# A change to a kernel

A Trainium2 kernel in raw Bass. Each change is traced through the code before it is run; then its result is given, and at the end why.

## The inputs

The reference program's inputs, by name, type and shape:

~~~text
L0_attn_x: float32 [8, 256, 128]
L0_attn_Wq: float32 [128, 128]
L0_attn_Wk: float32 [128, 128]
L0_attn_Wv: float32 [128, 128]
L0_attn_Wo: float32 [128, 128]
L0_attn_lq1: float32 [8]
L0_attn_lk1: float32 [8]
L0_attn_lq2: float32 [8]
L0_attn_lk2: float32 [8]
L0_ffn_Wr: float32 [128, 8]
L0_ffn_br: float32 [8]
L0_ffn_W1: float32 [8, 128, 512]
L0_ffn_b1: float32 [8, 512]
L0_ffn_g1: float32 [8, 512]
L0_ffn_be1: float32 [8, 512]
L0_ffn_W2: float32 [8, 512, 128]
L0_ffn_b2: float32 [8, 128]
L0_ffn_g2: float32 [8, 128]
L0_ffn_be2: float32 [8, 128]
~~~

## The kernel

This version passes the check below. Parts that the changes do not touch are left out, as marked.

~~~python
from contextlib import ExitStack
import math
import concourse.bass as bass
from concourse import mybir
F32 = mybir.dt.float32
BF16 = mybir.dt.bfloat16
I32 = mybir.dt.int32
U32 = mybir.dt.uint32
ALU = mybir.AluOpType
ACT = mybir.ActivationFunctionType
X = mybir.AxisListType.X
P = 128
BATCH, SEQ, DIM = 8, 256, 128
TOK = BATCH * SEQ
TT = TOK // P
# ... lines 16 to 21 stand in the diff
VD = DIM // HEADS
SLOTS, MAXSLOT = 8, 6
LAMBDA_INIT = 0.8 - 0.6 * math.exp(-0.3 * 6)
GUARD = 2.0 ** 60
A_STEPS, B_STEPS, D_STEPS = 10, 5, 5
PACK = 8
def experts(eng, eid, n, count):
    v = eng.value_load(eid[0:1, bass.ds(n, 1)], min_val=0, max_val=NE ** PACK - 1)
    return [(v >> (3 * k)) & (NE - 1) for k in range(count)]
class Steps:
    def __init__(self, eng, sem):
        self.eng, self.sem, self.n = eng, sem, 0
    def __call__(self, ins):
        ins.then_inc(self.sem, 1)
        self.n += 1
        self.eng.wait_ge(self.sem, self.n)
class LoopSteps:
    def __init__(self, eng, sem):
        self.eng, self.sem, self.base, self.n = eng, sem, 0, 0
    def start(self, base):
        self.base, self.n = base, 0
    def __call__(self, ins):
        ins.then_inc(self.sem, 1)
        self.n += 1
        self.eng.wait_ge(self.sem, self.base + self.n)
def build(nc, x, Wq, Wk, Wv, Wo, lq1, lk1, lq2, lk2, Wr, br, W1, b1, g1, be1, W2, b2, g2, be2, out, stages=("f1", "at", "f2")):
    with ExitStack() as ctx:
        def sb(name, shape, dt=F32):
# ... lines 50 to 59 stand in the diff
        xn = sb("xn", [P, TT, DIM])
        w1s = sb("w1s", [P, NE * FF])
        w2s = sb("w2s", [P, NE, FC, DIM])
        w2c = sb("w2c", [P, NE * FC * DIM])
        wrs = sb("wrs", [P, NE])
        rows = sb("rows", [96, P])
        cols = sb("cols", [P, 96])
# ... lines 67 to 73 stand in the diff
        b1p = sb("b1p", [3, NE * FF], BF16)
        ident = sb("ident", [P, P])
        ones = sb("ones", [P, P])
        mean_w = sb("mean_w", [P, P])
        ones16 = sb("ones16", [P, P], BF16)
        before = sb("before", [P, P], BF16)
        eps_c = sb("eps_c", [P, 1])
# ... lines 81 to 88 left out
        mv = sb("mv", [P, TT, 2])
# ... lines 90 to 94 left out
        oh = sb("oh", [P, TOPK, TT, NE])
        m12 = sb("m12", [P, TOPK, TT])
        mw = sb("mw", [P, TT])
        picked = sb("picked", [P, TT, NE], BF16)
        gate = sb("gate", [P, TOPK, TT])
        gden = sb("gden", [P, TT])
# ... lines 101 to 104 left out
        tri = sb("tri", [P, NE, NE])
        rank = sb("rank", [P, TT, NE])
        posf = sb("posf", [P, TOPK * TT])
        posi = sb("posi", [P, TOPK * TT], I32)
# ... lines 109 to 115 stand in the diff
        slot_f = sb("slot_f", [P, 40])
        slot_i = sb("slot_i", [P, 40], U32)
        slot_u = sb("slot_u", [P, 40], U32)
        dest_f = sb("dest_f", [P, 40])
        dest_u = sb("dest_u", [P, 40], U32)
        ecmp = sb("ecmp", [1, 48, NE])
        eidf = sb("eidf", [1, 48])
# ... lines 123 to 142 stand in the diff
        s_ld_w = sem("s_ld_w")
        s_ld_w2 = sem("s_ld_w2")
        s_ld_w1 = sem("s_ld_w1")
        s_bc = sem("s_bc")
        s_ld_a = sem("s_ld_a")
        s_lam = sem("s_lam")
        s_const = sem("s_const")
        s_pool = sem("s_pool")
        s_dve = sem("s_dve")
        s_cols = sem("s_cols")
        s_colc = sem("s_colc")
        s_b1 = sem("s_b1")
        s_b1d = sem("s_b1d")
        s_w2g = sem("s_w2g")
        s_mean = sem("s_mean")
# ... lines 158 to 163 stand in the diff
        mask_k = sb("mask_k", [P, P], BF16)
        neg_half = sb("neg_half", [P, 32])
        wrow = sb("wrow", [P, 4, DIM])
        wqkvo = sb("wqkvo", [P, 4, DIM])
# ... lines 168 to 171 left out
        neg_lam = sb("neg_lam", [P, 1])
        ast = sb("ast", [P, 2, 6])
        amv = sb("amv", [P, 2, 2])
        ave = sb("ave", [P, 2])
# ... lines 176 to 189 stand in the diff
        mx = sb("mx", [P, 2 * SUB])
        mpart = sb("mpart", [P, 2, P], BF16)
        prob = sb("prob", [P, 2, 2, 3 * P])
        rsum = sb("rsum", [P, 2, SUB])
        ow = sb("ow", [P, 2, SUB, VD])
        od = sb("od", [P, 2, HEADS, VD])
        osq = sb("osq", [P, 2, HEADS, VD])
        oms = sb("oms", [P, 2 * HEADS])
        orr = sb("orr", [P, 2 * HEADS])
        vnew = sb("vnew", [P, 2, DIM])
        oT = sb("oT", [P, 2 * P])
# ... lines 201 to 217 stand in the diff
                    sp.wait_ge(S[f"yld{b % 2}"], b // 2 * 32)
                for k in range(TOPK):
                    sp.dma_start(yk[:, k, 2 * b:2 * b + 2, :], rows_k[:, k, 2 * b:2 * b + 2, :]).then_inc(S[f"yld{b % 2}"], 16)
            if last:
                for b in range(BATCH):
                    sp.wait_ge(S["comb"], 2 * b + 2)
                    sp.dma_start(out[b].rearrange("(u p) d -> p u d", p=P), xs[:, 2 * b:2 * b + 2, :]).then_inc(s_out, 16)
        def moe_gpsimd(pool, S):
            pool.wait_ge(S["xnst"], 16)
            pool.wait_ge(S["slot"], 1)
            def gather(n, u):
# ... lines 229 to 250 stand in the diff
                act.wait_ge(S["xnTp"], g + 1)
                if g:
                    act.wait_ge(S["lgp"], g)
# ... lines 254 to 299 stand in the diff
                pe.wait_ge(S["xn"], 4 * g + 4)
                if g >= 2:
                    pe.wait_ge(S["xnTc"], g - 1)
                for j in range(4):
                    last = pe.transpose(bank[g % 2][:, j * P:(j + 1) * P], xn[:, 4 * g + j, :], ident[:])
                last.then_inc(S["xnTp"], 1)
                pe.wait_ge(S["xnTc"], g + 1)
# ... lines 307 to 309 left out
                last.then_inc(S["lgp"], 1)
            pe.wait_ge(S["picked"], 1)
# ... lines 312 to 318 left out
            for t in range(TT):
                last = pe.matmul(bank[4][:, 0:NE], ones16[:], picked[:, t, :], start=(t == 0), stop=(t == TT - 1))
            last.then_inc(S["rankp"], 1)
            for c in range(TOPK * TT):
                if c % 8 == 0:
                    pe.wait_ge(S["oh"], c // 8 + 1)
                last = pe.matmul(bank[5][:, 0:80], oh_lo[:, c, :], oh_hi[:, c, :, :], start=(c == 0), stop=(c == TOPK * TT - 1))
            last.then_inc(S["slotp"], 1)
            pe.wait_ge(S["eid"], 1)
# ... lines 328 to 382 stand in the diff
            for t in range(TT):
                dve.bn_stats(stats[:, t, :], xs[:, t, :]).then_inc(S["lstep"], 1)
            for t in range(TT):
                dve.wait_ge(S["lstep"], t + 1)
                dve.bn_aggr(mv[:, t, :], stats[:, t, :]).then_inc(S["mv"], 1)
            dve.wait_ge(S["sd"], 1)
            step(dve.reciprocal(rstd[:], sdev[:]))
            for t in range(TT):
                dve.tensor_scalar(xn[:, t, :], xs[:, t, :], mv[:, t, 0:1], rstd[:, t:t + 1],
                                  ALU.subtract, ALU.mult).then_inc(S["xn"], 1)
            dve.wait_ge(S["lgp"], 4)
# ... lines 394 to 405 left out
            dve.tensor_tensor(picked[:], oh[:, 0], oh[:, 1], ALU.add).then_inc(S["picked"], 1)
            dve.tensor_tensor(mw[:], m12[:, 1, :], m12[:, 0, :], ALU.subtract).then_inc(S["top"], 1)
            dve.wait_ge(S["rankp"], 1)
# ... lines 409 to 423 left out
            for q in range(4):
# ... lines 425 to 431 left out
                dve.tensor_scalar(oh_hi[:, c, 1, :], oh_hi[:, c, 1, :], row_id[:], None, ALU.mult).then_inc(S["oh"], 1)
# ... lines 433 to 443 left out
            ins.then_inc(S["eid"], 1)
            dve.wait_ge(S["slotp"], 1)
            step(dve.tensor_copy(slot_t[:], bank[5][:, 40:80]))
            step(dve.scalar_tensor_tensor(slot_f[:], bank[5][:, 0:40], float(P), slot_t[:], ALU.mult, ALU.add))
            step(dve.tensor_scalar(slot_i[:], slot_f[:], float(TOK - 1), None, ALU.add))
            dve.tensor_scalar(slot_u[:], slot_i[:], TOK - 1, None, ALU.bitwise_and).then_inc(S["slot"], 1)
            step(dve.scalar_tensor_tensor(dest_f[:], slot_f[:], 0.0, spare[:], ALU.is_equal, ALU.mult))
            dve.tensor_tensor(dest_u[:], dest_f[:], slot_f[:], ALU.add).then_inc(S["dest"], 1)
# ... lines 452 to 515 stand in the diff
                for t in (2 * b, 2 * b + 1):
                    if k:
                        dve.wait_ge(S["pcomb"], t + 1)
                    dve.scalar_tensor_tensor(xs[:, t, :], yk[:, k, t, :], gate[:, k, t:t + 1], xs[:, t, :], ALU.mult, ALU.add
                                             ).then_inc(S["comb" if k else "pcomb"], 1)
        def turns(eng, turn):
            for t in range(3):
                turn(t, t % 2)
            with eng.Fori(0, (BATCH - 3) // 2) as i:
                for u in range(2):
                    turn(i * 2 + (3 + u), (3 + u) % 2)
            for t in range(BATCH - 1, BATCH + 3):
                turn(t, t % 2)
        def stages_of(t):
# ... lines 530 to 535 stand in the diff
                hold_pool(S["pcomb"], b * 2 + 1)
                pool.tensor_tensor(ysum[:], y[:, 0], y[:, 1], ALU.add).then_inc(S["pcomb"], 1)
                hold_pool(S["pcomb"], b * 2 + 2)
                x2 = xs[:, bass.ds(b * 2, 2), :]
                pool.tensor_tensor(x2, x2, ysum[:], ALU.add).then_inc(S["comb"], 1)
            def hold_pool(semaphore, n):
                pool.wait_ge(semaphore, n)
                pool.tensor_tensor(gpad[:, 1:2], eps_c[0:1, :], eps_c[0:1, :], ALU.add)
            def turn(t, par):
# ... lines 545 to 548 left out
                if D_:
                    pool.wait_ge(A["msq"], t - 2)
                    pool.tensor_tensor(orr[:], oms[:], neg_half[:, 0:2 * HEADS], ALU.pow).then_inc(A["rms"], 1)
# ... lines 552 to 555 left out
        def att_scalar(act):
# ... lines 557 to 559 left out
            act.copy(wqkvo[:, 1:3], bank[7][:, P:3 * P].rearrange("p (a b) -> p a b", a=2)).then_inc(A["wTc"], 1)
            act.wait_ge(A["lam"], 1)
            act.activation(lam_e[:], lam_s[:], ACT.Exp).then_inc(A["lame"], 1)
            def turn(t, par):
# ... lines 564 to 569 left out
                def expo(g):
                    act.wait_ge(A["st"], c * 8 + g + 1)
# ... lines 572 to 581 left out
                if C_:
                    act.wait_ge(A["mTp"], c + 1)
                    act.copy(mxT[:], bank[1][:, 0:3 * P // 2].bitcast(BF16)).then_inc(A["mTc"], 1)
# ... lines 585 to 591 left out
                if A_:
                    act.wait_ge(A["xTp"], t + 1)
                    act.copy(axT[:], bank[1][:, 0:2 * P]).then_inc(A["xTc"], 1)
# ... lines 595 to 597 left out
                if A_:
                    for u in range(2):
# ... lines 600 to 603 left out
                        act.copy(qk[:, :, u, :], o[:, 0:2 * DIM].rearrange("p (a b) -> p a b", a=2)).then_inc(A["qkv"], 1)
                        act.copy(vnew[:, u, :], o[:, 2 * DIM:3 * DIM]).then_inc(A["vc"], 1)
# ... lines 606 to 609 left out
                if D_:
                    act.wait_ge(A["oTp"], d + 1)
                    act.copy(oT[:], bank[1][:, 0:2 * P]).then_inc(A["oTc"], 1)
                if C_:
                    expo(6)
                    expo(7)
                if A_:
                    turned(kT, bank[2][:], "k", 0, t, par)
            turns(act, turn)
        def att_tensor(pe):
            pe.wait_ge(s_ld_a, 80)
            for j in range(4):
                last = pe.transpose(bank[7][:, j * P:(j + 1) * P], wrow[:, j, :], ident[:])
            last.then_inc(A["wT"], 1)
            pe.wait_ge(A["wTc"], 1)
            def turn8(src, u, dst):
                for hp in range(HEADS):
# ... lines 627 to 629 left out
            def turn(t, par):
# ... lines 631 to 664 left out
                def values(g):
# ... lines 666 to 669 left out
                    at = dict(tile_position=(0, 32 * (g % 4)))
# ... lines 671 to 738 left out
        def att_vector(dve, step):
            dve.wait_ge(s_ld_a, 80)
            step(dve.tensor_tensor(lam_p[:], lam_in[:, 0:4:2, :], lam_in[:, 1:4:2, :], ALU.mult))
            dve.tensor_reduce(lam_s[:], lam_p[:], X, ALU.add).then_inc(A["lam"], 1)
# ... lines 743 to 747 left out
            def statistics(a):
                for u in range(2):
                    dve.bn_stats(ast[:, u, :], xs[:, bass.ds(a * 2 + u, 1), :]).then_inc(A["astep"], 1)
                    a_step.n += 1
                dve.wait_ge(A["astep"], a_step.base + a_step.n)
                dve.memset(hold[:, 0:1], 0.0)
                for u in range(2):
                    dve.bn_aggr(amv[:, u, :], ast[:, u, :]).then_inc(A["astep"], 1)
                    a_step.n += 1
                dve.wait_ge(A["astep"], a_step.base + a_step.n)
                dve.tensor_scalar(ave[:], amv[:, :, 1], EPS, None, ALU.add).then_inc(A["var"], 1)
            def norm(a):
                dve.wait_ge(A["rs"], a + 1)
                for u in range(2):
# ... lines 762 to 768 stand in the diff
                    a_step(dve.tensor_scalar(qk2, qk2, GUARD, -GUARD, ALU.min, ALU.max))
                a_step(dve.tensor_copy(part[:, j], qk2))
                if j < 2:
                    a_step(dve.tensor_tensor(qk2, qk2, part[:, j], ALU.subtract))
            def pieces(a):
                if not (isinstance(a, int) and a == 0):
# ... lines 775 to 802 left out
            def weigh(d):
# ... lines 804 to 808 left out
                second = rsum[:].rearrange("p u (j s g) -> p (u j) s g", s=2, g=4)[:, :, 1, :]
# ... lines 810 to 836 left out
                    dve.wait_ge(sems["f1"]["comb"], t + 1)
# ... lines 838 to 874 left out
                    assert b_step.n == B_STEPS, b_step.n
                if D_:
                    assert d_step.n == D_STEPS, d_step.n
# ... lines 878 to 884 stand in the diff
            step(dve.tensor_tensor(b1lo[:], b1lo[:], b1hi[:, 1, :], ALU.subtract))
            dve.tensor_copy(b1hi[:, 2, :], b1lo[:]).then_inc(s_b1, 1)
            w2cv = w2c[:].rearrange("p (a c d) -> p a c d", a=NE, c=FC)
            dve.wait_ge(s_b2m, 1)
            for h in range(2):
                step(dve.tensor_copy(b2p[:, 512 * h:512 * h + 512], bank[6 + h][:]))
            dve.sem_inc(s_b2c, 1)
# ... lines 892 to 901 left out
        def weights_tensor(pe):
            pe.wait_ge(s_colc, 1)
            pe.wait_ge(s_ld_w2, 16)
            for h in range(2):
                for a in range(4):
                    e = 4 * h + a
                    o = bank[6 + h][:, a * DIM:(a + 1) * DIM]
                    for c in range(FC):
                        j = 32 + e * FC + c
# ... lines 911 to 916 stand in the diff
                for c in range(FC):
                    last = pe.matmul(bank[1 + h][:].rearrange("p (a d) -> p a d", d=DIM), mean_w[:],
                                     w2cv[:, 4 * h:4 * h + 4, c, :], start=(c == 0), stop=(c == FC - 1))
# ... lines 920 to 924 left out
        def _(sp):
            sp.dma_start(xs[:], x.rearrange("b (u p) d -> p (b u) d", p=P)).then_inc(s_ld_x, 16)
            sp.dma_start(wrs[:], Wr).then_inc(s_ld_w, 16)
            sp.dma_start(rows[0:32, :], g1.rearrange("a (c p) -> (a c) p", p=P)).then_inc(s_ld_w, 16)
            sp.dma_start(rows[32:64, :], be1.rearrange("a (c p) -> (a c) p", p=P)).then_inc(s_ld_w, 16)
# ... lines 930 to 935 stand in the diff
                sp.dma_start(wrow[:, j, :], w).then_inc(s_ld_a, 16)
            sp.wait_ge(s_b1, 1)
            for j in range(3):
                sp.dma_start(b1p[j:j + 1, :], b1hi[:, j, :]).then_inc(s_b1d, 16)
            for k in sems:
                moe_sync(sp, sems[k], k == list(sems)[-1])
            sp.wait_ge(s_out, 16 * BATCH)
        @block.gpsimd
        def _(pool):
            st = Steps(pool, s_pool)
            st(pool.memset(ones[:], 1.0))
            pool.affine_select(out=ident[:], in_=ones[:], compare_op=ALU.is_equal, fill=0.0, base=0,
                               pattern=[[-1, P]], channel_multiplier=1).then_inc(s_const, 1)
            pool.memset(mean_w[:], 1.0 / FF).then_inc(s_const, 1)
            pool.memset(eps_c[:], EPS).then_inc(s_const, 1)
            st(pool.memset(ones16[:], 1.0))
            pool.affine_select(out=before[:], in_=ones16[:], compare_op=ALU.is_gt, fill=0.0, base=0,
                               pattern=[[1, P]], channel_multiplier=-1).then_inc(s_const, 1)
            st(pool.memset(e_lt[:], 1.0))
            pool.affine_select(out=e_lt[:], in_=e_lt[:], compare_op=ALU.is_gt, fill=0.0, base=0,
                               pattern=[[1, NE], [-1, NE]], channel_multiplier=0).then_inc(s_const, 1)
            io = dict(channel_multiplier=0, allow_small_or_imprecise_dtypes=True)
            pool.iota(first_w[:], pattern=[[-1, NE]], base=NE, **io).then_inc(s_const, 1)
            pool.iota(lo_iota[:], pattern=[[1, P]], base=0, **io).then_inc(s_const, 1)
            pool.iota(tile_iota[:], pattern=[[1, 48]], base=0, **io).then_inc(s_const, 1)
            pool.iota(tcol[:], pattern=[[TT, TOPK], [1, TT]], base=0, **io).then_inc(s_const, 1)
            pool.iota(spare[:], pattern=[[P, 40]], base=1 + TOPK * TOK, channel_multiplier=1, allow_small_or_imprecise_dtypes=True).then_inc(s_const, 1)
            pool.iota(row_id[:], pattern=[[0, 1]], base=1, channel_multiplier=1, allow_small_or_imprecise_dtypes=True).then_inc(s_const, 1)
# ... lines 964 to 966 left out
            pool.affine_select(out=mask_k[:], in_=mask_q[:], compare_op=ALU.is_ge, fill=-BIG, base=0,
                               pattern=[[1, P]], channel_multiplier=-1).then_inc(s_const, 1)
            pool.wait_ge(s_const, 12)
            pool.affine_select(out=mask_q[:], in_=mask_q[:], compare_op=ALU.is_ge, fill=-BIG, base=0,
                               pattern=[[-1, P]], channel_multiplier=1).then_inc(s_const, 1)
# ... lines 972 to 976 left out
            st(pool.affine_select(out=sel2[:], in_=sel2[:], compare_op=ALU.is_ge, fill=0.0, base=0,
                                  pattern=[[-64, 2], [-3, HEADS]], channel_multiplier=1))
            st(pool.affine_select(out=sel2[:], in_=sel2[:], compare_op=ALU.is_ge, fill=0.0, base=2,
                                  pattern=[[64, 2], [3, HEADS]], channel_multiplier=-1))
            pool.tensor_tensor(sel[:], sel2[:, 0, :], sel2[:, 1, :], ALU.add).then_inc(s_const, 1)
            st(pool.memset(vaug[:], 0.0))
            pool.memset(vaug[:, :, :, :, VD:VD + 1], 1.0).then_inc(s_const, 1)
# ... lines 984 to 991 stand in the diff
            for h in range(2):
                pool.tensor_tensor(w2c[:].rearrange("p (a d) -> p a d", d=DIM)[:, 16 * h:16 * h + 16, :],
                                  w2s[:, 4 * h:4 * h + 4].rearrange("p a c d -> p (a c) d"),
# ... lines 995 to 1000 stand in the diff
            att_gpsimd(pool, sems["f1"])
            moe_gpsimd(pool, sems["f2"])
        @block.scalar
# ... lines 1004 to 1013 stand in the diff
                att_tensor(pe) if k == "at" else moe_tensor(pe, sems[k], n == 0)
        @block.vector
        def _(dve):
# ... lines 1017 to 1019 left out
            moe_vector(dve, sems["f1"], step, True)
            att_vector(dve, step)
            moe_vector(dve, sems["f2"], step, False)
            for b in range(BATCH):
                combine_vector(dve, sems["f2"], b)
# ... lines 1025 to 1028 left out
def kernel(**inputs):
# ... lines 1030 to 1035 left out
    for name in _INS:
        a = _np.ascontiguousarray(inputs[name])
        arrays[f"in_{name}_dram"] = a
        args.append(nc.dram_tensor(f"in_{name}_dram", a.shape, _mybir.dt.from_np(a.dtype), kind="ExternalInput").ap())
    args.append(nc.dram_tensor("out_0_dram", (BATCH, SEQ, DIM), F32, kind="ExternalOutput").ap())
# ... lines 1041 to 1043 left out
~~~

## The check

Each version is built for the chip and then run in the instruction-level simulator with its race detector on. The run must end, and the outputs must be finite and agree with the reference within bounds. A version can fail by a data race, a semaphore race, a deadlock, NaN or inf, wrong values, a read of memory that it has not written, or a refusal by the build. The simulator fills memory that was never written with NaN and refuses most reads of bytes that still belong to an earlier tile.

## Change 1, to the kernel above

~~~diff
--- before.py
+++ after.py
@@ -16,6 +16,7 @@
 NE, TOPK, FF = 8, 2, 512
 FC = FF // P
 SLOT_TILES = TOPK * TOK // P + NE - 1
+PAIRS = (SLOT_TILES + 1) // 2
 EPS = 1e-5
 BIG = 3.0e38
 HEADS, HD, SUB = 8, 8, 16
@@ -50,10 +51,9 @@
             return ctx.enter_context(nc.sbuf_tensor(name, shape, dt))
         def sem(name):
             return ctx.enter_context(nc.semaphore(name))
-        bank = [ctx.enter_context(nc.psum_tensor(f"bank{i}", [P, 512], F32)) for i in range(3)]
-        quad = ctx.enter_context(nc.psum_tensor("quad", [P, 4, 512], F32))
-        bank += [quad[:, i, :] for i in range(4)]
-        bank.append(ctx.enter_context(nc.psum_tensor("bank7", [P, 512], F32)))
+        banks = ctx.enter_context(nc.psum_tensor("bank", [P, 8, 512], F32))
+        bank = [banks[:, i, :] for i in range(8)]
+        quad = banks[:, 3:7, :]
         xn_dram = nc.dram_tensor("xn_scratch", [TOK, DIM], F32).ap()
         y_dram = nc.dram_tensor("y_scratch", [1 + TOPK * TOK + 40 * P, DIM], F32).ap()
         xs = sb("xs", [P, TT, DIM])
@@ -67,7 +67,14 @@
         b2row = sb("b2row", [1, NE * DIM])
         b2p = sb("b2p", [P, NE * DIM])
         g2b = sb("g2b", [P, NE * DIM])
-        be2b = sb("be2b", [P, NE * DIM])
+        be2r = sb("be2r", [NE, DIM])
+        be2p = sb("be2p", [P, DIM])
+        rep8 = sb("rep8", [NE, P])
+        own_t = sb("own_t", [P, TT])
+        be2x = sb("be2x", [P, TT, DIM])
+        gmix = sb("gmix", [P, TOPK, TT, NE])
+        gsum = sb("gsum", [P, TT * NE])
+        gsT = sb("gsT", [P, P])
         brb = sb("brb", [P, NE])
         b1lo = sb("b1lo", [32, P])
         b1hi = sb("b1hi", [32, 3, P], BF16)
@@ -109,7 +116,8 @@
         hi_i = sb("hi_i", [P, TOPK * TT], I32)
         hi_f = sb("hi_f", [P, TOPK * TT])
         lo_f = sb("lo_f", [P, TOPK * TT])
-        oh_lo = sb("oh_lo", [P, TOPK * TT, P], BF16)
+        wide16 = sb("wide16", [P, 2 * HEADS * 2 * P], BF16)
+        oh_lo = wide16[:].rearrange("p (a e) -> p a e", e=P)
         oh_hi = sb("oh_hi", [P, TOPK * TT, 2, 40], BF16)
         tcol = sb("tcol", [P, TOPK * TT])
         slot_t = sb("slot_t", [P, 40])
@@ -123,20 +131,21 @@
         epk = sb("epk", [1, 2, 40])
         eid = sb("eid", [1, 40], I32)
         xg = sb("xg", [P, 4, DIM])
-        xT = sb("xT", [P, 2, P])
-        hh = sb("hh", [P, 2, FF])
-        hT = sb("hT", [P, 2, FF])
-        st1 = sb("st1", [P, 2, 6])
-        mv1 = sb("mv1", [P, 2, 2])
-        sd1 = sb("sd1", [P, 2, 1])
-        r1 = sb("r1", [P, 2, 1])
-        yy = sb("yy", [P, 2, DIM])
-        st2 = sb("st2", [P, 2, 6])
-        mv2 = sb("mv2", [P, 2, 2])
-        sd2 = sb("sd2", [P, 2, 1])
-        r2 = sb("r2", [P, 2, 1])
-        yz = sb("yz", [P, 2, DIM])
-        yo = sb("yo", [P, 2, DIM])
+        xT = sb("xT", [P, 2, 2, P])
+        wide32 = sb("wide32", [P, 2 * 2 * FF])
+        hh = wide32[:].rearrange("p (u j f) -> p u j f", u=2, j=2)
+        hT = sb("hT", [P, 2, 2, FF])
+        st1 = sb("st1", [P, 2, 2, 6])
+        mv1 = sb("mv1", [P, 2, 2, 2])
+        sd1 = sb("sd1", [P, 2, 2])
+        r1 = sb("r1", [P, 2, 2])
+        yy = sb("yy", [P, 2, 2, DIM])
+        st2 = sb("st2", [P, 2, 2, 6])
+        mv2 = sb("mv2", [P, 2, 2, 2])
+        sd2 = sb("sd2", [P, 2, 2])
+        r2 = sb("r2", [P, 2, 2])
+        yz = sb("yz", [P, 2, 2, DIM])
+        yo = sb("yo", [P, 2, 2, DIM])
         yk = sb("yk", [P, TOPK, TT, DIM])
         ysum = sb("ysum", [P, 2, DIM])
         s_ld_x = sem("s_ld_x")
@@ -158,6 +167,9 @@
         s_w2c = sem("s_w2c")
         s_b2m = sem("s_b2m")
         s_b2c = sem("s_b2c")
+        s_be2m = sem("s_be2m")
+        s_be2c = sem("s_be2c")
+        s_be2x = sem("s_be2x")
         s_out = sem("s_out")
         ident16 = sb("ident16", [P, P], BF16)
         mask_q = sb("mask_q", [P, P], BF16)
@@ -176,14 +188,14 @@
         ars = sb("ars", [P, 2])
         axn = sb("axn", [P, 2, DIM])
         axT = sb("axT", [P, 2 * P])
-        qk = sb("qk", [P, 2, 2, DIM])
-        part = sb("part", [P, 3, 2, 2 * DIM], BF16)
+        qk = hT[:, 0, 0, :].rearrange("p (a u d) -> p a u d", a=2, u=2)
+        part = hT[:, 1].bitcast(BF16).rearrange("p j f -> p (j f)")[:, 0:3 * 4 * DIM].rearrange("p (j w e) -> p j w e", j=3, w=2)
         q6 = sb("q6", [P, 2 * SUB, SLOTS, HD], BF16)
         k6 = sb("k6", [P, 2 * SUB, SLOTS, HD], BF16)
         vaug = sb("vaug", [P, 2, 2, HEADS, 32])
         oTs = sb("oTs", [P, 2, 2, 2 * P])
-        kT = sb("kT", [P, 2, HEADS, 2 * P], BF16)
-        qT = sb("qT", [P, 2, HEADS, 2 * P], BF16)
+        kT = wide16[:].rearrange("p (u g e) -> p u g e", u=2, g=HEADS)
+        qT = wide32[:].bitcast(BF16).rearrange("p (u g e) -> p u g e", u=2, g=HEADS)
         mxT = sb("mxT", [P, 3 * P], BF16)
         sel = sb("sel", [P, HEADS], BF16)
         sel2 = sb("sel2", [P, 2, HEADS])
@@ -201,17 +213,17 @@
         a_names = ("wT wTc lam lame var rs xn xTp xTc proj qkv vc kcopy kTp kTc qTp qTc s smax mparts mTp mTc "
                    "st prob o oTv ot ow msq rms onorm oTp oTc res x2 vaug astep bstep dstep").split()
         A = {n: sem(f"at_{n}") for n in a_names}
-        names = ("mv sd xn xnst xnTp xnTc lgp top gexp gate picked rankp oh slotp slot eid "
+        names = ("mv sd xn xnst xnTp xnTc lgp top gexp picked rankp oh slotp slot eid "
                  "xg0 xg1 xg2 xg3 xTp xTc h relu bn mv1 sq1 hTp hTc A ya mv2 sq2 yz yf yst0 yst1 "
-                 "dest yld0 yld1 pcomb comb lstep").split()
+                 "dest yld0 yld1 pcomb comb lstep gsum gTp gTc be2 be2a").split()
         sems = {k: {n: sem(f"{k}_{n}") for n in names} for k in stages if k != "at"}
         block = ctx.enter_context(nc.Block())
         NCONST = 17
         def moe_sync(sp, S, last):
             sp.wait_ge(S["xn"], TT)
             sp.dma_start(xn_dram.rearrange("(t p) d -> p t d", p=P), xn[:]).then_inc(S["xnst"], 16)
-            sp.wait_ge(S["yst0"], 16 * ((SLOT_TILES + 1) // 2))
-            sp.wait_ge(S["yst1"], 16 * (SLOT_TILES // 2))
+            sp.wait_ge(S["yst0"], 16 * PAIRS)
+            sp.wait_ge(S["yst1"], 16 * (SLOT_TILES - PAIRS))
             rows_k = y_dram[1:1 + TOPK * TOK, :].rearrange("(k t p) d -> p k t d", k=TOPK, p=P)
             for b in range(BATCH):
                 if b >= 2:
@@ -229,22 +241,25 @@
                 pool.indirect_dma_start(out=xg[:, u, :], out_offset=None, in_=xn_dram,
                                         in_offset=bass.IndirectOffsetOnAxis(ap=slot_u[:, n:n + 1], axis=0)
                                         ).then_inc(S[f"xg{u}"], 16)
-            def store(n, u):
-                pool.wait_ge(S["yf"], n + 1)
-                pool.indirect_dma_start(out=y_dram, out_offset=bass.IndirectOffsetOnAxis(ap=dest_u[:, n:n + 1], axis=0),
-                                        in_=yo[:, u, :], in_offset=None).then_inc(S[f"yst{u}"], 16)
+            def store(p, j):
+                pool.wait_ge(S["yf"], p + 1)
+                pool.indirect_dma_start(out=y_dram, out_offset=bass.IndirectOffsetOnAxis(ap=dest_u[:, 2 * p + j:2 * p + j + 1], axis=0),
+                                        in_=yo[:, p % 2, j, :], in_offset=None).then_inc(S[f"yst{p % 2}"], 16)
+            tiles = [range(min(2, SLOT_TILES - 2 * p)) for p in range(PAIRS)]
             for n in range(4):
                 gather(n, n)
             pool.wait_ge(S["dest"], 1)
-            for n in range(SLOT_TILES):
-                if n + 4 < SLOT_TILES:
-                    pool.wait_ge(S["xTp"], n + 1)
-                    gather(n + 4, n % 4)
-                if n >= 2:
-                    store(n - 2, n % 2)
-            store(SLOT_TILES - 2, 1)
-            store(SLOT_TILES - 1, 0)
-        def moe_scalar(act, S):
+            for p in range(PAIRS):
+                if p + 2 < PAIRS:
+                    pool.wait_ge(S["xTp"], p + 1)
+                    for j in tiles[p + 2]:
+                        gather(2 * p + 4 + j, 2 * (p % 2) + j)
+                if p >= 1:
+                    for j in tiles[p - 1]:
+                        store(p - 1, j)
+            for j in tiles[PAIRS - 1]:
+                store(PAIRS - 1, j)
+        def moe_scalar(act, S, first):
             act.wait_ge(S["mv"], TT)
             act.activation(sdev[:], mv[:, :, 1], ACT.Sqrt, bias=eps_c[:]).then_inc(S["sd"], 1)
             for g in range(4):
@@ -254,46 +269,62 @@
                 act.copy(xnT[:], bank[g % 2][:].rearrange("p (a b) -> p a b", a=4)).then_inc(S["xnTc"], 1)
             act.wait_ge(S["top"], 1)
             act.activation(gden[:], mw[:], ACT.Exp).then_inc(S["gexp"], 1)
-            def copy_xT(m, u):
+            if first:
+                act.wait_ge(s_be2m, 1)
+                act.copy(be2p[:], bank[0][:, 0:DIM]).then_inc(s_be2c, 1)
+            act.wait_ge(S["gTp"], 1)
+            act.copy(gsT[:], bank[6][:, 0:P]).then_inc(S["gTc"], 1)
+            def copy_xT(m, u, k=2):
                 act.wait_ge(S["xTp"], m + 1)
                 if not (isinstance(m, int) and m < 2):
                     act.wait_ge(S["h"], m - 1)
-                act.copy(xT[:, u, :], bank[0][:, 0:P]).then_inc(S["xTc"], 1)
-            def relu(m, u):
+                act.copy(xT[:, u, 0:k, :], bank[0][:, 0:k * P].rearrange("p (j e) -> p j e", j=k)).then_inc(S["xTc"], 1)
+            def relu(m, u, k=2):
                 act.wait_ge(S["h"], m + 1)
                 if not (isinstance(m, int) and m < 2):
                     act.wait_ge(S["hTp"], m - 1)
                     act.wait_ge(S["bn"], m - 1)
-                act.activation(hh[:, u, :], bank[1 + u][:], ACT.Relu).then_inc(S["relu"], 1)
-            def sqrt1(m, u):
+                act.activation(hh[:, u, 0:k, :], banks[:, 1 + 2 * u:1 + 2 * u + k, :], ACT.Relu).then_inc(S["relu"], 1)
+            def sqrt1(m, u, k=2):
                 act.wait_ge(S["mv1"], m + 1)
-                act.activation(sd1[:, u, :], mv1[:, u, 1:2], ACT.Sqrt, bias=eps_c[:]).then_inc(S["sq1"], 1)
-            def sqrt2(m, u):
+                act.activation(sd1[:, u, 0:k], mv1[:, u, 0:k, 1], ACT.Sqrt, bias=eps_c[:]).then_inc(S["sq1"], 1)
+            def sqrt2(m, u, k=2):
                 act.wait_ge(S["mv2"], m + 1)
-                act.activation(sd2[:, u, :], mv2[:, u, 1:2], ACT.Sqrt, bias=eps_c[:]).then_inc(S["sq2"], 1)
-            def body(n, u, do_x=True, do_h=True, lag=True):
+                act.activation(sd2[:, u, 0:k], mv2[:, u, 0:k, 1], ACT.Sqrt, bias=eps_c[:]).then_inc(S["sq2"], 1)
+            def finish(m, u, k=2):
+                act.wait_ge(S["yz"], m + 1)
+                if not (isinstance(m, int) and m < 2):
+                    act.wait_ge(S[f"yst{u}"], (m - u) * 16)
+                for j in range(k):
+                    last = act.activation(yo[:, u, j, :], yz[:, u, j, :], ACT.Copy, scale=r2[:, u, j:j + 1])
+                last.then_inc(S["yf"], 1)
+            def body(n, u, kx=2, kh=2, k=2, lag=True):
                 act.wait_ge(S["hTp"], n + 1)
                 if not (isinstance(n, int) and n < 2):
                     act.wait_ge(S["A"], n - 1)
-                act.copy(hT[:, u, :], bank[3 + u][:]).then_inc(S["hTc"], 1)
-                if do_x:
-                    copy_xT(n + 2, u)
-                sqrt1(n, u)
-                if do_h:
-                    relu(n + 1, 1 - u)
+                act.copy(hT[:, u, 0:k, :], banks[:, 5:5 + k, :]).then_inc(S["hTc"], 1)
+                if kx:
+                    copy_xT(n + 2, u, kx)
+                sqrt1(n, u, k)
                 if lag:
                     sqrt2(n - 1, 1 - u)
+                if kh:
+                    relu(n + 1, 1 - u, kh)
+                if lag:
+                    finish(n - 1, 1 - u)
             copy_xT(0, 0)
             copy_xT(1, 1)
             relu(0, 0)
             body(0, 0, lag=False)
             body(1, 1)
-            with act.Fori(1, (SLOT_TILES - 3) // 2) as i:
+            with act.Fori(1, PAIRS // 2 - 2) as i:
                 for u in range(2):
                     body(i * 2 + u, u)
-            for n in range(SLOT_TILES - 3, SLOT_TILES):
-                body(n, n % 2, do_x=n + 2 < SLOT_TILES, do_h=n + 1 < SLOT_TILES)
-            sqrt2(SLOT_TILES - 1, (SLOT_TILES - 1) % 2)
+            left = [min(2, max(0, SLOT_TILES - 2 * p)) for p in range(PAIRS + 2)]
+            for n in range(PAIRS - 4, PAIRS):
+                body(n, n % 2, kx=left[n + 2], kh=left[n + 1], k=left[n])
+            sqrt2(PAIRS - 1, (PAIRS - 1) % 2, left[PAIRS - 1])
+            finish(PAIRS - 1, (PAIRS - 1) % 2, left[PAIRS - 1])
         def moe_tensor(pe, S, first):
             pe.wait_ge(s_const, NCONST)
             for g in range(4):
@@ -328,55 +359,69 @@
             if first:
                 weights_tensor(pe)
                 pe.wait_ge(s_ld_w1, 16)
+            pe.wait_ge(S["gsum"], 1)
+            pe.transpose(bank[6][:, 0:P], gsum[:], ident[:]).then_inc(S["gTp"], 1)
+            pe.wait_ge(S["gTc"], 1)
+            pe.wait_ge(s_be2x, 1)
+            for q in range(4):
+                pe.matmul(bank[3 + q][:], gsT[:], be2x[:, 4 * q:4 * q + 4, :], start=True, stop=True).then_inc(S["be2"], 1)
             pe.wait_ge(s_w2c, 2)
             pe.wait_ge(s_b1d, 48)
             pe.wait_ge(s_b2c, 1)
-            def turn_x(m, i, q):
-                pe.wait_ge(S[f"xg{q}"], i * 16 + 16)
+            def turn_x(m, i, u, k=2):
                 if not (isinstance(m, int) and m == 0):
                     pe.wait_ge(S["xTc"], m)
-                pe.transpose(bank[0][:, 0:P], xg[:, q, :], ident[:]).then_inc(S["xTp"], 1)
-            def hidden(m, u, e):
+                for j in range(k):
+                    pe.wait_ge(S[f"xg{2 * u + j}"], i * 16 + 16)
+                    last = pe.transpose(bank[0][:, j * P:j * P + P], xg[:, 2 * u + j, :], ident[:])
+                last.then_inc(S["xTp"], 1)
+            def hidden(m, u, es):
                 pe.wait_ge(S["xTc"], m + 1)
                 if not (isinstance(m, int) and m < 2):
                     pe.wait_ge(S["relu"], m - 1)
-                pe.matmul(bank[1 + u][:], ones16[0:3, :], b1p[:, bass.ds(e * FF, FF)], start=True, stop=False)
-                pe.matmul(bank[1 + u][:], xT[:, u, :], w1s[:, bass.ds(e * FF, FF)], start=False, stop=True).then_inc(S["h"], 1)
-            def turn_h(n, u):
+                for j, e in enumerate(es):
+                    pe.matmul(bank[1 + 2 * u + j][:], ones16[0:3, :], b1p[:, bass.ds(e * FF, FF)], start=True, stop=False)
+                    last = pe.matmul(bank[1 + 2 * u + j][:], xT[:, u, j, :], w1s[:, bass.ds(e * FF, FF)], start=False, stop=True)
+                last.then_inc(S["h"], 1)
+            def turn_h(n, u, k=2):
                 pe.wait_ge(S["relu"], n + 1)
                 if not (isinstance(n, int) and n == 0):
                     pe.wait_ge(S["hTc"], n)
-                for c in range(FC):
-                    last = pe.transpose(bank[3 + u][:, c * P:c * P + P], hh[:, u, c * P:(c + 1) * P], ident[:])
+                for j in range(k):
+                    for c in range(FC):
+                        last = pe.transpose(bank[5 + j][:, c * P:c * P + P], hh[:, u, j, c * P:(c + 1) * P], ident[:])
                 last.then_inc(S["hTp"], 1)
-            def second(n, u, e):
+            def second(n, u, es):
                 pe.wait_ge(S["hTc"], n + 1)
-                if not (isinstance(n, int) and n < 2):
-                    pe.wait_ge(S["ya"], n - 1)
-                for c in range(FC):
-                    last = pe.matmul(bank[5 + u][:, 0:DIM], hT[:, u, c * P:(c + 1) * P],
-                                     w2c[:, bass.ds(e * (FC * DIM) + c * DIM, DIM)], start=(c == 0), stop=(c == FC - 1))
+                if not (isinstance(n, int) and n < 1):
+                    pe.wait_ge(S["ya"], n)
+                for j, e in enumerate(es):
+                    for c in range(FC):
+                        last = pe.matmul(bank[7][:, j * DIM:(j + 1) * DIM], hT[:, u, j, c * P:(c + 1) * P],
+                                         w2c[:, bass.ds(e * (FC * DIM) + c * DIM, DIM)], start=(c == 0), stop=(c == FC - 1))
                 last.then_inc(S["A"], 1)
-            def body(n, i, q, e, do_x=True, do_h=True):
-                turn_h(n, q % 2)
-                if do_x:
-                    turn_x(n + 2, i + (q + 2) // 4, (q + 2) % 4)
-                if do_h:
-                    hidden(n + 1, 1 - q % 2, e[1])
-                second(n, q % 2, e[0])
+            def body(n, i, u, e, kx=2, kh=2, k=2):
+                turn_h(n, u, k)
+                if kx:
+                    turn_x(n + 2, i + 1, u, kx)
+                if kh:
+                    hidden(n + 1, 1 - u, e[2:2 + kh])
+                second(n, u, e[0:k])
             turn_x(0, 0, 0)
             turn_x(1, 0, 1)
-            e = experts(pe, eid, 0, 5)
-            hidden(0, 0, e[0])
-            for n in range(4):
-                body(n, 0, n, e[n:])
-            with pe.Fori(1, (SLOT_TILES - 3) // 4) as i:
-                e = experts(pe, eid, i * 4, 5)
-                for q in range(4):
-                    body(i * 4 + q, i, q, e[q:])
-            e = experts(pe, eid, SLOT_TILES - 3, 3)
-            for n in range(SLOT_TILES - 3, SLOT_TILES):
-                body(n, n // 4, n % 4, e[n - SLOT_TILES + 3:], do_x=n + 2 < SLOT_TILES, do_h=n + 1 < SLOT_TILES)
+            e = experts(pe, eid, 0, 6)
+            hidden(0, 0, e[0:2])
+            pe.wait_ge(S["be2a"], 4)
+            for n in range(2):
+                body(n, 0, n, e[2 * n:])
+            with pe.Fori(1, PAIRS // 2 - 2) as i:
+                e = experts(pe, eid, i * 4, 6)
+                for u in range(2):
+                    body(i * 2 + u, i, u, e[2 * u:])
+            left = [min(2, max(0, SLOT_TILES - 2 * p)) for p in range(PAIRS + 2)]
+            e = experts(pe, eid, 2 * PAIRS - 8, 7)
+            for n in range(PAIRS - 4, PAIRS):
+                body(n, n // 2, n % 2, e[2 * (n - PAIRS + 4):], kx=left[n + 2], kh=left[n + 1], k=left[n])
         def moe_vector(dve, S, step, first):
             if first:
                 dve.wait_ge(s_ld_x, 16)
@@ -452,64 +497,83 @@
             dve.wait_ge(S["gexp"], 1)
             step(dve.tensor_scalar(m12[:, 0, :], gden[:], 2.0, 2.0, ALU.mult, ALU.add))
             step(dve.reciprocal(gate[:, 0, :], m12[:, 0, :]))
-            dve.tensor_tensor(gate[:, 1, :], gate[:, 0, :], gden[:], ALU.mult).then_inc(S["gate"], 1)
+            step(dve.tensor_tensor(gate[:, 1, :], gate[:, 0, :], gden[:], ALU.mult))
+            for k in range(TOPK):
+                step(dve.tensor_tensor(gmix[:, k], oh[:, k], gate[:, k, :, None].to_broadcast([P, TT, NE]), ALU.mult))
+            dve.tensor_tensor(gsum[:], gmix[:, 0].rearrange("p t a -> p (t a)"), gmix[:, 1].rearrange("p t a -> p (t a)"),
+                              ALU.add).then_inc(S["gsum"], 1)
             if first:
                 weights_vector(dve, step)
+            for q in range(4):
+                dve.wait_ge(S["be2"], q + 1)
+                x4 = xs[:, 4 * q:4 * q + 4, :]
+                dve.tensor_tensor(x4, x4, bank[3 + q][:].rearrange("p (t d) -> p t d", t=4), ALU.add).then_inc(S["be2a"], 1)
             ls = LoopSteps(dve, S["lstep"])
             PER = 4
-            def stats1(m, u):
+            def stats1(m, u, k=2):
                 dve.wait_ge(S["relu"], m + 1)
                 if not (isinstance(m, int) and m < 2):
                     dve.wait_ge(S["sq1"], m - 1)
-                dve.bn_stats(st1[:, u, :], hh[:, u, :]).then_inc(S["bn"], 1)
+                for j in range(k):
+                    last = dve.bn_stats(st1[:, u, j, :], hh[:, u, j, :])
+                last.then_inc(S["bn"], 1)
                 dve.wait_ge(S["bn"], m + 1)
                 dve.memset(hold[:, 0:1], 0.0)
-                dve.bn_aggr(mv1[:, u, :], st1[:, u, :]).then_inc(S["mv1"], 1)
-            def y_part(m, u, e):
+                for j in range(k):
+                    last = dve.bn_aggr(mv1[:, u, j, :], st1[:, u, j, :])
+                last.then_inc(S["mv1"], 1)
+            def y_part(m, u, es):
+                k = len(es)
                 ls.start(m * PER + TT)
                 dve.wait_ge(S["sq1"], m + 1)
-                ls(dve.reciprocal(r1[:, u, :], sd1[:, u, :]))
+                ls(dve.reciprocal(r1[:, u, 0:k], sd1[:, u, 0:k]))
                 dve.wait_ge(S["A"], m + 1)
-                dve.scalar_tensor_tensor(yy[:, u, :], bank[5 + u][:, 0:DIM], r1[:, u, :],
-                                         b2p[:, bass.ds(e * DIM, DIM)], ALU.mult, ALU.add).then_inc(S["ya"], 1)
+                for j, e in enumerate(es):
+                    last = dve.scalar_tensor_tensor(yy[:, u, j, :], bank[7][:, j * DIM:(j + 1) * DIM], r1[:, u, j:j + 1],
+                                                    b2p[:, bass.ds(e * DIM, DIM)], ALU.mult, ALU.add)
+                last.then_inc(S["ya"], 1)
                 dve.wait_ge(S["ya"], m + 1)
-                ls(dve.tensor_scalar(yy[:, u, :], yy[:, u, :], 0.0, None, ALU.max))
-                dve.bn_stats(st2[:, u, :], yy[:, u, :]).then_inc(S["lstep"], 1)
+                ls(dve.tensor_scalar(yy[:, u, 0:k, :], yy[:, u, 0:k, :], 0.0, None, ALU.max))
+                for j in range(k):
+                    last = dve.bn_stats(st2[:, u, j, :], yy[:, u, j, :])
+                last.then_inc(S["lstep"], 1)
                 dve.wait_ge(S["lstep"], m * PER + TT + 3)
                 dve.memset(hold[:, 1:2], 0.0)
-                dve.bn_aggr(mv2[:, u, :], st2[:, u, :]).then_inc(S["mv2"], 1)
-            def y_norm(m, u, e):
+                for j in range(k):
+                    last = dve.bn_aggr(mv2[:, u, j, :], st2[:, u, j, :])
+                last.then_inc(S["mv2"], 1)
+            def y_norm(m, u, es):
+                k = len(es)
                 ls.base, ls.n = m * PER + TT, 3
-                dve.wait_ge(S["mv2"], m + 1)
-                dve.scalar_tensor_tensor(yz[:, u, :], yy[:, u, :], mv2[:, u, 0:1], g2b[:, bass.ds(e * DIM, DIM)],
-                                         ALU.subtract, ALU.mult).then_inc(S["yz"], 1)
                 dve.wait_ge(S["sq2"], m + 1)
-                ls(dve.reciprocal(r2[:, u, :], sd2[:, u, :]))
                 if not (isinstance(m, int) and m < 2):
-                    dve.wait_ge(S[f"yst{u}"], (m - u) * 8)
-                dve.scalar_tensor_tensor(yo[:, u, :], yz[:, u, :], r2[:, u, :], be2b[:, bass.ds(e * DIM, DIM)],
-                                         ALU.mult, ALU.add).then_inc(S["yf"], 1)
-            def body(n, u, e=None, do_h=True):
-                if e is not None:
-                    y_part(n - 1, 1 - u, e)
-                if do_h:
-                    stats1(n + 1, 1 - u)
-                if e is not None:
-                    y_norm(n - 1, 1 - u, e)
+                    dve.wait_ge(S["yf"], m - 1)
+                dve.reciprocal(r2[:, u, 0:k], sd2[:, u, 0:k]).then_inc(S["lstep"], 1)
+                for j, e in enumerate(es):
+                    last = dve.scalar_tensor_tensor(yz[:, u, j, :], yy[:, u, j, :], mv2[:, u, j, 0:1], g2b[:, bass.ds(e * DIM, DIM)],
+                                                    ALU.subtract, ALU.mult)
+                last.then_inc(S["yz"], 1)
+            def body(n, u, es=None, kh=2):
+                if es is not None:
+                    y_part(n - 1, 1 - u, es)
+                    y_norm(n - 1, 1 - u, es)
+                if kh:
+                    stats1(n + 1, 1 - u, kh)
+            left = [min(2, max(0, SLOT_TILES - 2 * p)) for p in range(PAIRS + 2)]
             stats1(0, 0)
-            e = experts(dve, eid, 0, 3)
+            e = experts(dve, eid, 0, 2)
             body(0, 0)
-            for n in range(1, 4):
-                body(n, n % 2, e[n - 1])
-            with dve.Fori(1, (SLOT_TILES - 3) // 4) as i:
-                e = experts(dve, eid, i * 4 - 1, 4)
-                for q in range(4):
-                    body(i * 4 + q, q % 2, e[q])
-            e = experts(dve, eid, SLOT_TILES - 4, 4)
-            for n in range(SLOT_TILES - 3, SLOT_TILES):
-                body(n, n % 2, e[n - SLOT_TILES + 3], do_h=n + 1 < SLOT_TILES)
-            y_part(SLOT_TILES - 1, 0, e[3])
-            y_norm(SLOT_TILES - 1, 0, e[3])
+            body(1, 1, e)
+            with dve.Fori(1, PAIRS // 2 - 2) as i:
+                e = experts(dve, eid, i * 4 - 2, 4)
+                for u in range(2):
+                    body(i * 2 + u, u, e[2 * u:2 * u + 2])
+            e = experts(dve, eid, 2 * PAIRS - 10, 8)
+            for n in range(PAIRS - 4, PAIRS):
+                body(n, n % 2, e[2 * (n - PAIRS + 4):2 * (n - PAIRS + 4) + 2], kh=left[n + 1])
+            e = experts(dve, eid, SLOT_TILES - 1, 1)
+            y_part(PAIRS - 1, (PAIRS - 1) % 2, e)
+            y_norm(PAIRS - 1, (PAIRS - 1) % 2, e)
         def combine_vector(dve, S, b):
             dve.wait_ge(S[f"yld{b % 2}"], 32 * (b // 2) + 32)
             for k in range(TOPK):
@@ -530,6 +594,8 @@
             return [not isinstance(t, int) or 0 <= t - k < BATCH for k in range(4)]
         def att_gpsimd(pool, S):
             def combine(b, par):
+                if isinstance(b, int) and b == 0:
+                    pool.wait_ge(S["be2a"], 4)
                 hold_pool(S[f"yld{par}"], (b - par) * 16 + 32)
                 y = yk[:, :, bass.ds(b * 2, 2), :]
                 pool.tensor_tensor(y, y, gate[:, :, bass.ds(b * 2, 2)][:, :, :, None].to_broadcast([P, TOPK, 2, DIM]), ALU.mult).then_inc(S["pcomb"], 1)
@@ -762,7 +828,7 @@
                     last = dve.tensor_scalar(axn[:, u, :], xs[:, bass.ds(a * 2 + u, 1), :].rearrange("p a e -> p (a e)"),
                                              amv[:, u, 0:1], ars[:, u:u + 1], ALU.subtract, ALU.mult)
                 last.then_inc(A["xn"], 1)
-            qk2 = qk[:].rearrange("p a u e -> p a (u e)")
+            qk2 = qk.rearrange("p a u e -> p a (u e)")
             def split(a, j):
                 if j == 0:
                     dve.wait_ge(A["qkv"], a * 2 + 2)
@@ -878,7 +944,7 @@
             turns(dve, turn)
             dve.wait_ge(A["x2"], BATCH)
         def weights_vector(dve, step):
-            dve.wait_ge(s_ld_w, 16 * 6)
+            dve.wait_ge(s_ld_w, 16 * 7)
             step(dve.tensor_copy(b1hi[:, 0, :], b1s[:]))
             step(dve.tensor_tensor(b1lo[:], b1s[:], b1hi[:, 0, :], ALU.subtract))
             step(dve.tensor_copy(b1hi[:, 1, :], b1lo[:]))
@@ -911,6 +977,8 @@
                         pe.matmul(o, cols[:, j:j + 1].to_broadcast([P, P]), w2s[:, e, c, :], start=(c == 0), stop=False)
                     last = pe.matmul(o, ones[0:1, :], b2row[:, e * DIM:(e + 1) * DIM], start=False, stop=True)
             last.then_inc(s_b2m, 1)
+            pe.matmul(bank[0][:, 0:DIM], rep8[:], be2r[:], start=True, stop=True
+                      ).then_inc(s_be2m, 1)
             w2cv = w2c[:].rearrange("p (a c d) -> p a c d", a=NE, c=FC)
             for h in range(2):
                 pe.wait_ge(s_w2g, h + 1)
@@ -930,6 +998,7 @@
             sp.dma_start(rows[64:96, :], b1.rearrange("a (c p) -> (a c) p", p=P)).then_inc(s_ld_w, 16)
             sp.dma_start(b1s[:], b1.rearrange("a (c p) -> (a c) p", p=P)).then_inc(s_ld_w, 16)
             sp.dma_start(b2row[:], b2.rearrange("(o a) d -> o (a d)", o=1)).then_inc(s_ld_w, 16)
+            sp.dma_start(be2r[:], be2).then_inc(s_ld_w, 16)
             sp.dma_start(w2s[:].rearrange("p a c d -> p (a c) d"), W2.rearrange("a (c p) d -> p (a c) d", p=P)).then_inc(s_ld_w2, 16)
             sp.dma_start(w1s[:].rearrange("p (a f) -> p a f", a=NE), W1.rearrange("a p f -> p a f")).then_inc(s_ld_w1, 16)
             for j, w in enumerate((Wq, Wk, Wv, Wo)):
@@ -984,8 +1053,12 @@
             pool.wait_ge(s_const, 16)
             pool.dma_start(brb[:], br.rearrange("(o a) -> o a", o=1).to_broadcast([P, NE])).then_inc(s_bc, 16)
             pool.dma_start(g2b[:], g2.rearrange("(o a) d -> o (a d)", o=1).to_broadcast([P, NE * DIM])).then_inc(s_bc, 16)
-            pool.dma_start(be2b[:], be2.rearrange("(o a) d -> o (a d)", o=1).to_broadcast([P, NE * DIM])).then_inc(s_bc, 16)
-            pool.wait_ge(s_bc, 48)
+            st(pool.tensor_copy(rep8[:].rearrange("p (t a) -> p t a", a=NE), ident[0:NE, None, 0:NE].to_broadcast([NE, TT, NE])))
+            st(pool.affine_select(out=own_t[:], in_=ones[:, 0:TT], compare_op=ALU.is_ge, fill=0.0, base=0,
+                                  pattern=[[-NE, TT]], channel_multiplier=1))
+            st(pool.affine_select(out=own_t[:], in_=own_t[:], compare_op=ALU.is_ge, fill=0.0, base=NE - 1,
+                                  pattern=[[NE, TT]], channel_multiplier=-1))
+            pool.wait_ge(s_bc, 32)
             pool.memset(gden[:], 0.0).then_inc(s_const, 1)
             pool.wait_ge(s_colc, 1)
             pool.wait_ge(s_ld_w2, 16)
@@ -995,6 +1068,9 @@
                                   cols[:, 16 * h:16 * h + 16, None].to_broadcast([P, 16, DIM]), ALU.mult).then_inc(s_w2g, 1)
             for j, w in enumerate((lq1, lk1, lq2, lk2)):
                 pool.dma_start(lam_in[:, j, :], w.rearrange("(o a) -> o a", o=1).to_broadcast([P, HD])).then_inc(s_lam, 16)
+            pool.wait_ge(s_be2c, 1)
+            pool.tensor_tensor(be2x[:], be2p[:, None, :].to_broadcast([P, TT, DIM]), own_t[:, :, None].to_broadcast([P, TT, DIM]),
+                               ALU.mult).then_inc(s_be2x, 1)
             pool.wait_ge(s_lam, 64)
             pool.memset(gpad[:, 0:1], 0.0).then_inc(s_ld_a, 16)
             moe_gpsimd(pool, sems["f1"])
@@ -1004,10 +1080,10 @@
         def _(act):
             act.wait_ge(s_const, NCONST)
             for k in stages:
-                att_scalar(act) if k == "at" else moe_scalar(act, sems[k])
+                att_scalar(act) if k == "at" else moe_scalar(act, sems[k], k == stages[0])
         @block.tensor
         def _(pe):
-            pe.wait_ge(s_ld_w, 16 * 6)
+            pe.wait_ge(s_ld_w, 16 * 7)
             pe.wait_ge(s_const, NCONST)
             pe.transpose(bank[6][:, 0:96], rows[:], ident[0:96, 0:96]).then_inc(s_cols, 1)
             for n, k in enumerate(stages):
~~~

### Trace

1. Hunks in order.
 - PAIRS = 20, since SLOT_TILES = 2·2048/128 + 7 = 39.
 - One PSUM tensor `banks`, [P, 8, 512].
 - be2b is replaced by be2r, be2p, rep8, own_t, be2x, gmix, gsum and gsT.
 - oh_lo/kT share wide16; hh/qT share wide32; qk and part lie in hT. Expert buffers gain a pair axis.
 - New semaphores s_be2m, s_be2c, s_be2x, gsum, gTp, gTc, be2, be2a; "gate" is dropped.
 - moe_sync totals; the Pool gather/store loop; ACT gets the be2p and gsT copies, paired bodies and `finish`.
 - PE: gsum transpose in bank 6, be2 matmuls in banks 3–6, paired bodies.
 - DVE: gmix/gsum, be2 added to xs, paired bodies.
 - Attention waits be2a; `qk.rearrange`; s_ld_w goes to 112; a be2p matmul in bank 0; Pool builds rep8, own_t, be2x.

2. Trip counts. The old `Fori(1, (SLOT_TILES - 3) // 4)` is (1, 9), with four bodies peeled and a tail from 36, so the end is exclusive. The new `Fori(1, PAIRS // 2 - 2)` is (1, 8): i = 1..7 gives pairs 2..15. Pairs 0, 1 are peeled and 16..19 are the tail. left[19] = 1, left[20] = left[21] = 0. Coverage is exact.

3. Expert indices. PE's tail reads 7 from tile 32: n = 18 uses e[4:6] and hidden e[6:7], which is tile 38; n = 19 uses e[6:7]. DVE's loop starts at 4i−2, so i = 1 gives tiles 2..5, pairs 1 and 2, matching n−1. Its tail reads tiles 30..37, then 38. At most 8 are unpacked, which is PACK.

4. DMA counts. Even pairs make 10·2 = 20 stores: 320 = 16·PAIRS. Odd pairs make 9·2+1 = 19: 304 = 16·19. `finish` waits yst at (m−u)·16: m = 4 needs pairs 0 and 2, four stores, 64. Pair m's stores need yf ≥ m+1, so they cannot fill that count. For gathers, slot 2u+j waits i·16+16, with i+1 for pair n+2; pair 2 waits 32 on xg0 and xg1, their second gathers.

5. Could the pipeline lock? PE body n at `turn_x(n+2)` needs Pool trip p = n, which follows store(n−2) in trip n−1, so yf ≥ n−1. ACT gives that in body n−1's finish(n−2), after DVE's y_norm(n−2), which needs second(n−2) from PE body n−2 and sqrt2(n−2) in ACT body n−1, ahead of relu(n). relu(n) needs hidden(n), from PE body n−1. `second(n)` waits ya ≥ n, from y_part(n−1), which needs A ≥ n only. No cycle.

6. Buffer reuse in the bodies. `relu(m)` waits bn and hTp at m−1, so hh[u] of m−2 is read out. hT waits A ≥ n−1. r2 and yz wait yf ≥ m−1, when pair m−2 is finished. lstep takes exactly 4 per pair: reciprocal, max, bn_stats, reciprocal, matching PER; bn_stats waits base+3. Bank 7 waits ya ≥ n; banks 5 and 6 wait hTc ≥ n.

7. The be2 arithmetic. rep8[e, t·8+a] = (e == a), so be2p[p] = be2[p % 8]. own_t keeps 0 ≤ p − 8t ≤ 7. gsT[t·8+a, p] times be2x sums gsum[p,t,a]·be2[a]: correct. The 3-D moving operand with a flat output is also the form of `oh_hi[:, c, :, :]` into bank[5][:, 0:80]. be2r is covered by s_ld_w 112; rep8 is complete before the gden memset that raises s_const to 17.

8. Aliases. wide16: oh_lo's readers end at slotp, before attention fills kT; `dve.wait_ge(A["x2"], BATCH)` ends attention before f2 writes it again. hh and hT are last read before the last stores, and attention's xs depends on combine, after yst. part needs 1536 BF16 of the 2048 in hT[:, 1]; qk needs 512 fp32. These close. Removed "gate": the f1 combine now waits `S["be2a"], 4`, later on DVE than gate.

9. Bank 0 for be2p: written by PE in weights_tensor after the xnT copies (xnTc waited). It is read by ACT, then s_be2c, then Pool's s_be2x, which PE waits before turn_x. Closed.

10. Bank 6 in the first stage. PE in weights_tensor writes the b2 constants to `bank[6 + h]` and does `last.then_inc(s_b2m, 1)`. DVE reads them in weights_vector: `dve.wait_ge(s_b2m, 1)`, `dve.tensor_copy(b2p[:, 512 * h:512 * h + 512], bank[6 + h][:])`, `dve.sem_inc(s_b2c, 1)`. The new PE lines after weights_tensor are `pe.wait_ge(S["gsum"], 1)` and `pe.transpose(bank[6][:, 0:P], gsum[:], ident[:])`. Does gsum order the transpose after the b2p copy? DVE's program has gsum's `.then_inc(S["gsum"], 1)` first and `if first: weights_vector(dve, step)` next. So gsum is raised before the copy of bank 6 is issued.

11. Is there another chain? After s_b2m, PE does the be2p matmul and waits s_w2g, which Pool raises after s_colc, s_ld_w2 and its multiply; nothing there depends on the b2p copy. s_mean runs from PE to DVE. s_ld_w1 is a load. The waits that do cover it, `pe.wait_ge(s_w2c, 2)` and `pe.wait_ge(s_b2c, 1)`, stand below the transpose and below the four be2 matmuls. Lines 920 to 924, with the end of weights_tensor, are left out; the s_b2c wait is kept further down.

12. What overlaps? With DVE still at the b1 pieces, PE can overwrite columns 0–127 of bank 6, which hold b2 of expert 4, before b2p is copied. The later be2 matmul with q = 3 writes all of bank 6 under the same missing order: s_be2x comes through ACT and Pool, not through DVE's copy. ACT's read of bank[6][:, 0:P] for gsT is also unordered with DVE's read. The Trainium skill's PSUM page says two engines on one bank and quadrant at once collide, and asks for a semaphore guard by bank. In the old code the first new use of bank 6 came after the s_b2c wait; the insertion was placed above it.

13. Remaining banks. Banks 3–5 are read by DVE for rank, tile counts and slots before gsum, as far as printed. hidden(0) uses banks 1 and 2 after s_w2c; banks 3–6 are reused after `pe.wait_ge(S["be2a"], 4)`. Space: 22 to 23 KiB added against 25 KiB removed per partition.

14. Forecast. Counts, indices, aliases and the lock check close. The one fault is the unordered pair on bank 6 in f1: DVE's b2p read against PE's gsum transpose. It exists on every schedule as a missing order, even if simulated timing happens to put the copy first, so a race report is the likely first failure. The remaining doubt is the omitted end of weights_tensor.

Verdict before the run: it fails with a data race (chance of passing: 17 in 100).

### Result

The version failed with a data race.

~~~text
PsumBankConflict: PSUM bank conflict (core 0): DVE READ(bank) and the earlier PE WRITE(bank) both use PSUM bank 6, partitions 0-31, and nothing orders them: the earlier instruction is PE instruction #148 and engine DVE is only synchronized with PE instructions through #138.
Prior Instruction I-1855 :  PE Matmult wait:S[f1_gsum]>=1 out=[dt.float32@bank_set+3072:[[4096, 128], [1, 128]]] in=[dt.float32@ident_set:[[128, 128], [1, 128]], dt.float32@gsum_set:[[128, 128], [1, 128]]] start_tensor_calc=True stop_tensor_calc=True is_transpose=True tile_size=(128, 128) tile_position=(0, 0)  update:S[f1_gTp]++1
Current Instruction I-5492 : DVE TensorCopy wait:S[s_b2m]>=1 out=[dt.float32@b2p_set:[[1024, 128], [1, 512]]] in=[dt.float32@bank_set+3072:[[4096, 128], [1, 512]]]  update:S[s_dve]++1
~~~

## Trying a fix

Steps 10 to 12 found it: PE #148, the f1_gsum transpose I-1855, and DVE's b2p TensorCopy I-5492 share bank 6. The repair here makes PE wait for s_b2c before that transpose; moving the existing wait also covers the q = 3 be2 matmul.

~~~diff
--- before.py
+++ after.py
@@ -360,4 +360,5 @@
                 weights_tensor(pe)
                 pe.wait_ge(s_ld_w1, 16)
+            pe.wait_ge(s_b2c, 1)
             pe.wait_ge(S["gsum"], 1)
             pe.transpose(bank[6][:, 0:P], gsum[:], ident[:]).then_inc(S["gTp"], 1)
@@ -368,5 +369,4 @@
             pe.wait_ge(s_w2c, 2)
             pe.wait_ge(s_b1d, 48)
-            pe.wait_ge(s_b2c, 1)
             def turn_x(m, i, u, k=2):
                 if not (isinstance(m, int) and m == 0):
~~~

`s_b2c` rises only after both b2p copies have been waited for, so every later PE write to bank 6 is ordered behind them. DVE needs only `s_b2m` and earlier events to raise it, and PE has already raised `s_b2m`, so no cycle appears. In f2 the count already stands at 1. No count or space changes. The remaining risk is a second fault in the large paired rewrite or at a left-out line that this race hid. Chance of passing: 85 in 100.

The patched version failed with a data race.

~~~text
PsumBankConflict: PSUM bank conflict (core 0): DVE READ(bank) and the earlier PE WRITE(bank) both use PSUM bank 7, partitions 0-31, and nothing orders them: the earlier instruction is PE instruction #585 and engine DVE is only synchronized with PE instructions through #581. Two engines may not access one 2048-byte PSUM bank within the same 32-partition quadrant at the same time, reads included and whether or not their bytes overlap (here partitions 0-127 on PE and 0-127 on DVE): the bank is one single-ported RAM per partition and the hardware does not arbitrate. On trn2 the NEFF runs to completion and NRT reports TRAINIUM_NC_ERROR_TYPE_PSUM_COLLISION (NRT_EXEC_COMPLETED_WITH_ERR, code 1004), a colliding read can return corrupted data and a colliding Activation or DVE write is mostly dropped; measured for every pairing of a PE write, an Activation read or write and a DVE read or write in one block, clean across quadrants and across banks. Order the two with a semaphore wait, or put them on different banks. (neuron-cc's scheduler fences such pairs, in a pass concourse does not run; Til
~~~

### A second try, on top of the first

The first fault is gone; another that it hid now shows. The message, cut at its end, has DVE reading bank 7, synchronized with PE through #581, while PE #585 wrote it. Counting from #148, the last `second` matmul of pair 19 is #581; the four `wrow` transposes of `att_tensor` are then #582 to #585. That `second` raises A, on which `y_part(19)` waits before its read. PE meanwhile waits only for `s_ld_a` before it turns `wrow` into `bank[7]`. The old products used `bank[5 + u]`, banks 5 and 6; the change moved them to `bank[7]`, so the line in `second` set the fault off. PE must wait until `ya` reaches PAIRS. Waiting at `att_tensor` keeps the paired layout; the f2 stage has no attention after it.

~~~diff
--- before.py
+++ after.py
@@ -685,4 +685,5 @@
         def att_tensor(pe):
             pe.wait_ge(s_ld_a, 80)
+            pe.wait_ge(sems["f1"]["ya"], PAIRS)
             for j in range(4):
                 last = pe.transpose(bank[7][:, j * P:(j + 1) * P], wrow[:, j, :], ident[:])
~~~

`ya` rises once per pair, after the last bank 7 read of that pair, so 20 means that `y_part(19)` has read. DVE reaches it from A and sq1, which PE and ACT raise before attention, so no cycle arises. Banks 0 to 6 are drained through xTc, relu and hTc. Inside f2, gsum follows the attention on DVE. A further fault in attention or f2, behind left-out lines, remains the risk. Chance of passing: 84 in 100.

The patched version passed the check.

The two runs confirm both orders: the first hunk alone removed the bank 6 report and exposed the bank 7 one, and with the second hunk added the check passes. The second hunk was not run alone, and nothing was run on a chip. The patch cures both faults. Raising `gsum` after `weights_vector` would also order bank 6.

## Why change 1 failed

A count orders only what its engine has finished or has waited for, directly or through other engines, before raising it, and the PSUM page asks for a semaphore guard by bank × quadrant. In the passing kernel the first write to bank 6 after `weights_tensor` came below the `s_b2c` wait. Bank 7 had no expert products there, so attention could write it without waiting for the last `y_part`; once it holds them, a wait has to cover that last read.

A chip could be harmed as well: expert 0's b2 is lost if the gsum transpose lands first, and simultaneous access to either bank is a collision (not run).

The trace in hindsight. Steps 10 to 12 decided the first fault: gsum precedes `weights_vector` on DVE.

- Step 5, "which needs A ≥ n only": `y_part(n−1)` first waits `sq1` ≥ n, which ACT raises in its body n−1; this closes no cycle, so the step's conclusion holds.
- Step 12, "b2 of expert 4": `bank[6 + h]` is bank 6 at h = 0, so columns 0–127 hold expert 0.
- Step 13, "22 to 23 KiB added": 24,288 bytes, 23.7 KiB, against 25,600 removed.
- Step 14, "The one fault": the second run showed another, at attention's transposes into `bank[7]`, which the trace did not examine.

Step 11 counts `s_w2c` as covering the copy; its increment is left out. The first run's report that nothing orders the two rules out a hidden wait for the copy at the end of `weights_tensor`.

To carry over. When new PE work on a PSUM bank is inserted above an existing wait, or a later phase's bank gains a new user, check that waits, directly or through other engines, order the other engines' last accesses to that bank and quadrant before the first new write.
